# A change to a kernel

A Trainium2 kernel in Tile. Each change is traced through the code before it is run; then its result is given, and at the end why.

## The inputs

From the reference program:

~~~python
kernel_name = 'mk_conv_attn_hybrid_d2_conv_nchw256_2a61af'
~~~

The reference program's inputs, by name, type and shape:

~~~text
x: float32 [8, 256, 32, 32]
L0_conv_norm1_w: float32 [256]
L0_conv_norm1_b: float32 [256]
L0_conv_norm2_w: float32 [256]
L0_conv_norm2_b: float32 [256]
L0_conv_gamma1: float32 [256, 1, 1]
L0_conv_gamma2: float32 [256, 1, 1]
L0_conv_qkv_w: float32 [512, 256]
L0_conv_qkv_g: float32 [512]
L0_conv_qkv_b: float32 [512]
L0_conv_qkv_m: float32 [512]
L0_conv_qkv_v: float32 [512]
L0_conv_pe_w: float32 [256, 1, 3, 3]
L0_conv_pe_g: float32 [256]
L0_conv_pe_b: float32 [256]
L0_conv_pe_m: float32 [256]
L0_conv_pe_v: float32 [256]
L0_conv_proj_w: float32 [256, 256]
L0_conv_proj_g: float32 [256]
L0_conv_proj_b: float32 [256]
L0_conv_proj_m: float32 [256]
L0_conv_proj_v: float32 [256]
L0_conv_pi_w: float32 [1024, 256]
L0_conv_dw_w: float32 [1024, 1, 3, 3]
L0_conv_fft_p: float32 [256, 1, 1, 8, 5]
L0_conv_po_w: float32 [256, 512]
L1_attn_WQ: float32 [256, 256]
L1_attn_WK: float32 [256, 256]
L1_attn_WV: float32 [256, 256]
L1_ffn_Wr: float32 [256, 8]
L1_ffn_br: float32 [8]
L1_ffn_W1: float32 [8, 256, 256]
L1_ffn_b1: float32 [8, 256]
L1_ffn_g1: float32 [8, 256]
L1_ffn_be1: float32 [8, 256]
L1_ffn_m1: float32 [8, 256]
L1_ffn_v1: float32 [8, 256]
L1_ffn_W2: float32 [8, 256, 256]
L1_ffn_b2: float32 [8, 256]
L1_ffn_g2: float32 [8, 256]
L1_ffn_be2: float32 [8, 256]
L1_ffn_m2: float32 [8, 256]
L1_ffn_v2: float32 [8, 256]
L1_ffn_Wo: float32 [8, 256, 256]
L1_ffn_bo: float32 [8, 256]
~~~

## The kernel

This version passes the check below. Parts that the changes do not touch are left out, as marked.

~~~python
import math
from contextlib import ExitStack
import concourse.bass as bass
import concourse.tile as tile
from concourse import mybir
from concourse.masks import make_identity
from concourse._compat import with_exitstack
F32 = mybir.dt.float32
F32R = mybir.dt.float32r
BF16 = mybir.dt.bfloat16
AF = mybir.ActivationFunctionType
ALU = mybir.AluOpType
AX = mybir.AxisListType
PSUM = bass.MemoryType.PSUM
DRAM = bass.MemoryType.DRAM
P = 128
B, C, H, W = 8, 256, 32, 32
N = H * W
HALF = 512
KC = C // P
NH, KD, HD = 4, 32, 64
HID = 2 * C
NE = 8
PS = 8
NT = N // P
QC = 256
BAND = PS * W
BN_EPS = 1e-5
RMS_EPS = 1e-6
LN_EPS = 1e-5
A_EPS = 1e-9
MOE_EPS = 1e-3
_VEC = [
    ("n1w", 2), ("n1b", 2), ("n2w", 2), ("n2b", 2), ("gam1", 2), ("gam2", 2),
    ("qkv_g", 4), ("qkv_b", 4), ("qkv_m", 4), ("qkv_v", 4),
    ("pe_g", 2), ("pe_b", 2), ("pe_m", 2), ("pe_v", 2),
    ("proj_g", 2), ("proj_b", 2), ("proj_m", 2), ("proj_v", 2),
    ("pe_w", 18), ("dw_w", 72),
    ("b1", 16), ("g1", 16), ("be1", 16), ("m1", 16), ("v1", 16),
    ("b2", 16), ("g2", 16), ("be2", 16), ("m2", 16), ("v2", 16),
    ("bo", 16),
]
_VOFF = {}
_n = 0
for _name, _w in _VEC:
# ... lines 46 to 51 stand in the diff
    tc: tile.TileContext,
    x: bass.AP,
    vecs: bass.AP,
    qkv_wT: bass.AP,
    proj_wT: bass.AP,
    pi_wT: bass.AP,
    po_wT: bass.AP,
    fft_pT: bass.AP,
    wqT: bass.AP,
    wkT: bass.AP,
    wvT: bass.AP,
    wr: bass.AP,
    br: bass.AP,
    w1: bass.AP,
    w2: bass.AP,
    wo: bass.AP,
    c_dft: bass.AP,
    c_idft: bass.AP,
    c_sel: bass.AP,
    out: bass.AP,
):
    nc = tc.nc
    xv = x.rearrange("b (k p) h w -> b p k (h w)", p=P)
    ov = out.rearrange("b (k p) h w -> b p k (h w)", p=P)
    const = ctx.enter_context(tc.tile_pool(name="const", bufs=1))
    dram = ctx.enter_context(tc.tile_pool(name="dram", bufs=1, space=DRAM))
    small = ctx.enter_context(tc.tile_pool(name="small", bufs=4))
    vec = const.tile([P, NVEC], F32, name="vec")
    nc.sync.dma_start(vec, vecs)
    def col(name, i=0, n=1):
        o, w = _VOFF[name]
        assert i + n <= w
        return vec[:, o + i : o + i + n]
    def cols(name):
        return col(name, 0, _VOFF[name][1])
    ident = const.tile([P, P], F32, name="ident")
    make_identity(nc, ident)
    mean_c = const.tile([P, P], F32, name="mean_c")
    nc.gpsimd.memset(mean_c, 1.0 / C)
    def const_col(val, name):
        c = const.tile([P, 1], F32, tag=name, name=name)
        nc.gpsimd.memset(c, val)
        return c
    eps_bn = const_col(BN_EPS, "eps_bn")
    eps_rms = const_col(RMS_EPS, "eps_rms")
    eps_ln = const_col(LN_EPS, "eps_ln")
    eps_moe = const_col(MOE_EPS, "eps_moe")
    def bn_fold(g, b, m, v, eps, name, extra=None):
        n = _VOFF[g][1]
        s = const.tile([P, n], F32, tag=f"{name}_s", name=f"{name}_s")
        o = const.tile([P, n], F32, tag=f"{name}_o", name=f"{name}_o")
        nc.scalar.activation(s, cols(v), AF.Sqrt, bias=eps)
        nc.vector.reciprocal(s, s)
        nc.vector.tensor_mul(s, s, cols(g))
        if extra is None:
            nc.vector.tensor_mul(o, cols(m), s)
            nc.vector.tensor_sub(o, cols(b), o)
        else:
            nc.vector.tensor_sub(o, cols(extra), cols(m))
            nc.vector.tensor_mul(o, o, s)
            nc.vector.tensor_add(o, o, cols(b))
        return s, o
    def transpose_rows(p, width, pT, q0, ps_t):
        nj = width // P
        for j0 in range(0, nj, 4):
            jn = min(4, nj - j0)
            tp = ps_t.tile([P, 4, P], F32, tag="tp", name="tp")
# ... lines 119 to 124 stand in the diff
        wpool = l0.enter_context(tc.tile_pool(name="w0", bufs=1))
        one = l0.enter_context(tc.tile_pool(name="one0", bufs=1))
        two = l0.enter_context(tc.tile_pool(name="two0", bufs=2))
        ps_s = l0.enter_context(tc.tile_pool(name="ps_s0", bufs=2, space=PSUM))
        ps_o = l0.enter_context(tc.tile_pool(name="ps_o0", bufs=1, space=PSUM))
        ps_m = l0.enter_context(tc.tile_pool(name="ps_m0", bufs=2, space=PSUM))
        def load_x(b):
            t[b] = two.tile([P, KC, N], F32, tag="t", name="t", bufs=3)
            nc.sync.dma_start(t[b], xv[b])
        load_x(0)
        qkvw = wpool.tile([P, KC, 2 * C], F32, name="qkvw")
        nc.sync.dma_start(qkvw, qkv_wT.rearrange("(k p) o -> p k o", p=P))
        projw = wpool.tile([P, KC, C], F32, name="projw")
        nc.sync.dma_start(projw, proj_wT.rearrange("(k p) o -> p k o", p=P))
        piw = wpool.tile([P, KC, 2 * HID], F32, name="piw")
        nc.sync.dma_start(piw, pi_wT.rearrange("(k p) o -> p k o", p=P))
        pow_ = wpool.tile([P, HID // P, C], F32, name="pow_")
        nc.sync.dma_start(pow_, po_wT.rearrange("(k p) o -> p k o", p=P))
        dft = wpool.tile([P, P], F32, name="dft")
        nc.sync.dma_start(dft, c_dft)
        idft = wpool.tile([P, P], F32, name="idft")
        nc.sync.dma_start(idft, c_idft)
        load_x(1)
        nf = PS * (PS // 2 + 1)
        filt = wpool.tile([P, 2, C], F32, name="filt")
        with tc.tile_pool(name="fset", bufs=1) as fset:
            sel = fset.tile([nf, P], F32, name="sel")
            nc.sync.dma_start(sel, c_sel)
            fp = fset.tile([nf, C], F32, name="fp")
            nc.sync.dma_start(fp, fft_pT)
            fps = ps_m.tile([P, HALF], F32, tag="mm", name="fps")
# ... lines 156 to 168 stand in the diff
        nc.gpsimd.memset(pick, 0.0)
        nc.gpsimd.affine_select(
            out=pick, in_=pick, compare_op=ALU.not_equal, fill=1.0, base=0,
            pattern=[[-1, NH], [0, P]], channel_multiplier=1,
        )
        nc.gpsimd.tensor_copy(pick_m, pick)
        pickr = one.tile([P, NH, HD], F32, tag="full", name="pickr")
        nc.gpsimd.memset(pickr, 0.0)
        for half in range(2):
            nc.gpsimd.affine_select(
                out=pickr, in_=pickr, compare_op=ALU.not_equal, fill=1.0, base=-(4 + 4 * half),
# ... lines 180 to 190 stand in the diff
            return p
        vpad = [padded(f"vpad{i}") for i in range(KC)]
        hpad = [padded(f"hpad{i}") for i in range(2)]
# ... lines 194 to 404 stand in the diff
        nc.sync.dma_start(t[b], t_d[b])
    zpool = ctx.enter_context(tc.tile_pool(name="z", bufs=1))
    wm = ctx.enter_context(tc.tile_pool(name="wm", bufs=1))
    z = [zpool.tile([P, KC, N], F32, tag=f"z{b}", name=f"z{b}") for b in range(B)]
    wrs = wm.tile([P, KC, NE], F32, name="wrs")
    nc.sync.dma_start(wrs, wr.rearrange("(k p) e -> p k e", p=P))
    brs = wm.tile([1, NE], F32, name="brs")
    nc.sync.dma_start(brs, br)
    ones1 = wm.tile([1, P], F32, name="ones1")
    nc.gpsimd.memset(ones1, 1.0)
    wT = wm.tile([NE, N], F32, name="wT")
    def layer_norm(b, work, ps_m):
        for h in range(2):
            hs = slice(h * HALF, (h + 1) * HALF)
            mu = ps_m.tile([P, HALF], F32, tag="mm", name="mu")
            for k in range(KC):
                nc.tensor.matmul(mu, mean_c, t[b][:, k, hs], start=(k == 0), stop=(k == KC - 1))
            sq = work.tile([P, KC, HALF], F32, tag="sq", name="sq")
            for k in range(KC):
                nc.vector.tensor_sub(z[b][:, k, hs], t[b][:, k, hs], mu)
                nc.gpsimd.tensor_mul(sq[:, k, :], z[b][:, k, hs], z[b][:, k, hs])
            var = ps_m.tile([P, HALF], F32, tag="mm", name="var")
            for k in range(KC):
                nc.tensor.matmul(var, mean_c, sq[:, k, :], start=(k == 0), stop=(k == KC - 1))
            r = work.tile([P, HALF], F32, tag="r", name="r")
            nc.scalar.activation(r, var, AF.Sqrt, bias=eps_ln)
            nc.vector.reciprocal(r, r)
            for k in range(KC):
                nc.vector.tensor_mul(z[b][:, k, hs], z[b][:, k, hs], r)
    with ExitStack() as l1:
        wpool = l1.enter_context(tc.tile_pool(name="w1", bufs=1))
        one = l1.enter_context(tc.tile_pool(name="one1", bufs=1))
        two = l1.enter_context(tc.tile_pool(name="two1", bufs=2))
        ps_s = l1.enter_context(tc.tile_pool(name="ps_s1", bufs=2, space=PSUM))
        ps_t = l1.enter_context(tc.tile_pool(name="ps_t1", bufs=2, space=PSUM))
        ps_m = l1.enter_context(tc.tile_pool(name="ps_m1", bufs=2, space=PSUM))
        ws = []
        for nm_, src in (("wq", wqT), ("wk", wkT), ("wv", wvT)):
            w_ = wpool.tile([P, KC, C], F32, tag=nm_, name=nm_)
            nc.sync.dma_start(w_, src.rearrange("(k p) o -> p k o", p=P))
            ws.append(w_)
        wq_s, wk_s, wv_s = ws
        feat = wpool.tile([P, KC, N], F32, name="feat")
        def causal_attention(b):
            layer_norm(b, one, ps_m)
            q = one.tile([P, KC, N], F32, tag="q", name="q")
            kk = one.tile([P, KC, N], F32, tag="k", name="kk")
            for g in range(KC):
                for h in range(2):
                    hs = slice(h * HALF, (h + 1) * HALF)
                    for w_, dst, sc in ((wq_s, q, 1.0 / math.sqrt(C)), (wk_s, kk, 1.0)):
                        pq = ps_m.tile([P, HALF], F32, tag="mm", name="pq1")
                        for k in range(KC):
                            nc.tensor.matmul(
                                pq, w_[:, k, g * P : (g + 1) * P], z[b][:, k, hs], start=(k == 0), stop=(k == KC - 1)
                            )
                        nc.scalar.activation(dst[:, g, hs], pq, AF.Copy, scale=sc)
            v = one.tile([P, NT, C], F32, tag="v", name="v")
            for j in range(0, NT, 2):
                pv = ps_m.tile([P, 2, C], F32, tag="mm", name="pv")
                for i in range(2):
                    js = slice((j + i) * P, (j + i + 1) * P)
                    for k in range(KC):
                        nc.tensor.matmul(pv[:, i, :], z[b][:, k, js], wv_s[:, k, :], start=(k == 0), stop=(k == KC - 1))
                nc.vector.tensor_copy(v[:, j : j + 2, :], pv)
            for qc in range(N // QC):
                nq = QC // P
                pT = one.tile([P, NT, QC], F32, tag="pT", name="pT1")
                for qt in range(nq):
                    i = qc * nq + qt
                    q0 = i * P
                    width = q0 + P
                    s = ps_s.tile([P, N], F32, tag="s", name="s1")
                    for h in range(2):
                        hs = slice(h * HALF, (h + 1) * HALF)
                        for k in range(KC):
                            nc.tensor.matmul(
                                s[:, hs], q[:, k, q0 : q0 + P], kk[:, k, hs], start=(k == 0), stop=(k == KC - 1)
                            )
                    nm = small.tile([P, 1], F32, tag="nm", name="nm1")
                    nc.vector.tensor_reduce(nm, s, AX.X, ALU.max, negate=True)
                    pr = two.tile([P, N], F32, tag="pr", name="pr1")
                    nc.scalar.activation(pr[:, :width], s[:, :width], AF.Exp, bias=nm)
# ... lines 488 to 496 left out
                    sm = small.tile([P, 1], F32, tag="sm", name="sm1")
                    nc.vector.scalar_tensor_tensor(
                        pr[:, :width], s[:, :width], 0.0, pr[:, :width], ALU.not_equal, ALU.mult, accum_out=sm
                    )
                    rs = small.tile([P, 1], F32, tag="rs", name="rs1")
                    nc.vector.tensor_scalar_add(rs, sm, A_EPS)
                    nc.vector.reciprocal(rs, rs)
                    nc.gpsimd.tensor_scalar(pr[:, :width], pr[:, :width], rs, 1.0, ALU.mult, ALU.mult)
                    transpose_rows(pr, width, pT, qt * P, ps_t)
                po = ps_m.tile([P, KC, QC], F32, tag="mm", name="po1")
                nj = (qc + 1) * nq
                for g in range(KC):
                    for j in range(nj):
                        c0 = max(0, j * P - qc * QC)
                        nc.tensor.matmul(
                            po[:, g, c0:], v[:, j, g * P : (g + 1) * P], pT[:, j, c0:], start=(j == 0), stop=(j == nj - 1)
                        )
                tb = t[b][:, :, qc * QC : (qc + 1) * QC]
                nc.vector.tensor_add(tb, tb, po)
        for b in range(B):
            causal_attention(b)
            layer_norm(b, one, ps_m)
# ... lines 519 to 522 left out
        nc.vector.tensor_scalar_mul(feat, feat, 1.0 / B)
        pwT = ps_s.tile([NE, N], F32, tag="s", name="pwT")
        for i in range(NT):
            lg = ps_m.tile([P, NE], F32, tag="mm", name="lg")
# ... lines 527 to 529 left out
            nm = small.tile([P, 1], F32, tag="nm", name="nmg")
            nc.vector.tensor_reduce(nm, lg, AX.X, ALU.max, negate=True)
            ge = small.tile([P, NE], F32, tag="ge", name="ge")
            sm = small.tile([P, 1], F32, tag="sm", name="smg")
            nc.scalar.activation(ge, lg, AF.Exp, bias=nm, accum_out=sm)
            rs = small.tile([P, 1], F32, tag="rs", name="rsg")
            nc.vector.reciprocal(rs, sm)
            nc.vector.tensor_scalar_mul(ge, ge, rs)
            nc.tensor.transpose(pwT[:, i * P : (i + 1) * P], ge, ident)
        nc.vector.tensor_copy(wT, pwT)
    with ExitStack() as l2:
        wp = l2.enter_context(tc.tile_pool(name="we", bufs=2))
        hp = l2.enter_context(tc.tile_pool(name="hp", bufs=2))
        ps = l2.enter_context(tc.tile_pool(name="ps2", bufs=8, space=PSUM))
        s1, o1 = bn_fold("g1", "be1", "m1", "v1", eps_moe, "bn1", extra="b1")
        s2, o2 = bn_fold("g2", "be2", "m2", "v2", eps_moe, "bn2", extra="b2")
        sel8 = hp.tile([NE, NE, P], F32, name="sel8", bufs=1)
# ... lines 547 to 556 left out
        for e in range(NE):
            w1s = wp.tile([P, KC, C], F32, tag="w1s", name="w1s")
            nc.sync.dma_start(w1s, w1[e].rearrange("(k p) o -> p k o", p=P))
            w2s = wp.tile([P, KC, C], F32, tag="w2s", name="w2s")
            nc.sync.dma_start(w2s, w2[e].rearrange("(k p) o -> p k o", p=P))
            wos = wp.tile([P, KC, C], F32, tag="wos", name="wos")
            nc.sync.dma_start(wos, wo[e].rearrange("(k p) o -> p k o", p=P))
            wb = wp.tile([P, N], F32, tag="wb", name="wb")
            for h in range(2):
                hs = slice(h * HALF, (h + 1) * HALF)
                pw = ps.tile([P, HALF], F32, tag="mm", name="pw")
                nc.tensor.matmul(pw, sel8[:, e, :], wT[:, hs], start=True, stop=True)
                nc.scalar.copy(wb[:, hs], pw)
            for b in range(B):
                for h in range(2):
                    hs = slice(h * HALF, (h + 1) * HALF)
                    def layer(dst, w_, src, sc, bi):
                        for g in range(KC):
                            pm = ps.tile([P, HALF], F32, tag="mm", name="pm")
                            for k in range(KC):
                                nc.tensor.matmul(
                                    pm, w_[:, k, g * P : (g + 1) * P], src[:, k, :], start=(k == 0), stop=(k == KC - 1)
                                )
                            c = KC * e + g
                            nc.scalar.activation(
                                dst[:, g, :], pm, AF.Relu, bias=bi[:, c : c + 1], scale=sc[:, c : c + 1]
                            )
                    h1 = hp.tile([P, KC, HALF], F32, tag="h1", name="h1")
                    layer(h1, w1s, z[b][:, :, hs], s1, o1)
                    h2 = hp.tile([P, KC, HALF], F32, tag="h2", name="h2")
                    layer(h2, w2s, h1, s2, o2)
                    for g in range(KC):
                        py = ps.tile([P, HALF], F32, tag="mm", name="pye")
                        for k in range(KC):
                            nc.tensor.matmul(
                                py, wos[:, k, g * P : (g + 1) * P], h2[:, k, :], start=(k == 0), stop=(k == KC - 1)
                            )
                        y = hp.tile([P, HALF], F32, tag="y", name="y", bufs=3)
                        nc.vector.scalar_tensor_tensor(
                            y, py, col("bo", KC * e + g), wb[:, hs], ALU.add, ALU.mult
                        )
                        nc.gpsimd.tensor_add(t[b][:, g, hs], t[b][:, g, hs], y)
# ... lines 599 to 604 left out
def _dft_constants(np):
    ps, nv = PS, PS // 2 + 1
    yy, xx = np.meshgrid(np.arange(ps), np.arange(ps), indexing="ij")
    basis, sel = [], []
    for v in range(nv):
        for u in range(ps):
            edge = v in (0, ps // 2)
            if edge and u > ps // 2:
                continue
            alone = edge and u in (0, ps // 2)
            row = np.zeros((ps, nv))
            row[u, v] += 0.5 if edge else 1.0
            if edge:
                row[(-u) % ps, v] += 0.5
            phase = 2.0 * np.pi * (u * yy + v * xx) / ps
            norm = np.sqrt((1.0 if alone else 2.0) / (ps * ps))
            basis.append(norm * np.cos(phase))
            sel.append(row)
            if not alone:
                basis.append(norm * np.sin(phase))
                sel.append(row)
    n = ps * ps
    basis, sel = np.stack(basis), np.stack(sel).reshape(n, ps * nv)
    dft = np.zeros((ps, 2, ps, 2, n))
    for k in range(2):
        dft[:, k, :, k, :] = basis.transpose(1, 2, 0)
    dft = dft.reshape(2 * n, 2 * n)
    sel = np.concatenate([sel, sel]).T
    return [np.ascontiguousarray(a, dtype=np.float32) for a in (dft, dft.T, sel)]
def kernel(**inputs):
# ... lines 635 to 637 left out
    from concourse import mybir as _mybir
    from concourse.bass_utils import run_bass_kernel_spmd as _run
    i = {k: _np.asarray(v) for k, v in inputs.items()}
    l0, l1 = "L0_conv_", "L1_ffn_"
    perm = _np.arange(C + 2 * NH * KD).reshape(NH, 2 * KD + HD)
    perm = _np.concatenate(
        [perm[:, :KD].reshape(-1), perm[:, KD : 2 * KD].reshape(-1), perm[:, 2 * KD :].reshape(-1)]
# ... lines 645 to 649 left out
    v = {
        "n1w": groups(i[l0 + "norm1_w"]), "n1b": groups(i[l0 + "norm1_b"]),
        "n2w": groups(i[l0 + "norm2_w"]), "n2b": groups(i[l0 + "norm2_b"]),
        "gam1": groups(i[l0 + "gamma1"]), "gam2": groups(i[l0 + "gamma2"]),
        "pe_w": taps(i[l0 + "pe_w"]), "dw_w": taps(i[l0 + "dw_w"]), "bo": groups(i[l1 + "bo"]),
# ... lines 655 to 662 left out
    dft, idft, sel = _dft_constants(_np)
    given = {
        "x": i["x"],
        "vecs": _np.concatenate([v[name] for name, _ in _VEC], axis=1),
# ... lines 667 to 670 left out
        "fft_pT": i[l0 + "fft_p"].reshape(C, -1).T,
# ... lines 672 to 679 left out
        "c_dft": dft,
        "c_idft": idft,
# ... lines 682 to 684 left out
    arrays, args = {}, []
    for name in _ARRAYS:
        a = _np.ascontiguousarray(given[name])
        arrays[f"in_{name}_dram"] = a
        args.append(nc.dram_tensor(f"in_{name}_dram", a.shape, _mybir.dt.from_np(a.dtype), kind="ExternalInput").ap())
    args.append(nc.dram_tensor("out_0_dram", (B, C, H, W), F32, kind="ExternalOutput").ap())
    with _tile.TileContext(nc) as tc:
        conv_attn_hybrid_kernel(tc, *args)
    r = _run(nc, [arrays], core_ids=[0])
    return r.results[0]["out_0_dram"]
~~~

## The check

Each version is built for the chip and then run in the instruction-level simulator with its race detector on. The run must end, and the outputs must be finite and agree with the reference within bounds. A version can fail by a data race, a semaphore race, a deadlock, NaN or inf, wrong values, a read of memory that it has not written, or a refusal by the build. The simulator fills memory that was never written with NaN and refuses most reads of bytes that still belong to an earlier tile. Tile gives a tile its slot at its first write; tiles of one tag take their slots in the order in which the code first writes them, while other ready work may be reordered; a deadlock over slots is found when the kernel is built.

## Change 1, to the kernel above

~~~diff
--- before.py
+++ after.py
@@ -46,6 +46,14 @@
     _VOFF[_name] = (_n, _w)
     _n += _w
 NVEC = _n
+class InOrder:
+    def __init__(self, tc, engine):
+        self._tc, self._engine = tc, engine
+    def __getattr__(self, name):
+        method = getattr(self._engine, name)
+        def call(*args, **kwargs):
+            return self._tc.keep_in_program_order(method(*args, **kwargs))
+        return call
 @with_exitstack
 def conv_attn_hybrid_kernel(
     ctx: ExitStack,
@@ -119,6 +127,7 @@
             for j in range(jn):
                 nc.tensor.transpose(tp[:, j, :], p[:, (j0 + j) * P : (j0 + j + 1) * P], ident)
             nc.scalar.copy(pT[:, j0 : j0 + jn, q0 : q0 + P], tp[:, :jn, :])
+    pe, act, dve, pool = (InOrder(tc, e) for e in (nc.tensor, nc.scalar, nc.vector, nc.gpsimd))
     t_d = [dram.tile([P, KC, N], F32, tag=f"td{b}", name=f"td{b}") for b in range(B)]
     t = [None] * B
     with ExitStack() as l0:
@@ -156,13 +165,34 @@
             nc.tensor.matmul(fps[:, :C], sel, fp, start=True, stop=True)
             nc.vector.tensor_copy(filt[:, 0, :], fps[:, :C])
             nc.vector.tensor_copy(filt[:, 1, :], fps[:, :C])
+        def through(w, bname, n, name):
+            ps = ps_m.tile([P, HALF], F32, tag="mm", name="thr")
+            for g in range(n):
+                for k in range(KC):
+                    nc.tensor.matmul(
+                        ps[:, g : g + 1], w[:, k, g * P : (g + 1) * P], col(bname, k), start=(k == 0), stop=(k == KC - 1)
+                    )
+            r = const.tile([P, n], F32, tag=name, name=name)
+            nc.vector.tensor_copy(r, ps[:, :n])
+            return r
         qkv_s, qkv_o = bn_fold("qkv_g", "qkv_b", "qkv_m", "qkv_v", eps_bn, "qkv")
+        qkv_n = through(qkvw, "n1b", 4, "qkv_n")
+        nc.vector.tensor_mul(qkv_n, qkv_n, qkv_s)
+        nc.vector.tensor_add(qkv_o, qkv_o, qkv_n)
         nc.vector.tensor_scalar_mul(qkv_s[:, 0:1], qkv_s[:, 0:1], KD ** -0.5)
         nc.vector.tensor_scalar_mul(qkv_o[:, 0:1], qkv_o[:, 0:1], KD ** -0.5)
         pe_s, pe_o = bn_fold("pe_g", "pe_b", "pe_m", "pe_v", eps_bn, "pe")
+        pe_w = const.tile([P, KC, 9], F32, name="pe_w")
+        for g in range(KC):
+            nc.vector.tensor_scalar_mul(pe_w[:, g, :], col("pe_w", 9 * g, 9), pe_s[:, g : g + 1])
         proj_s, proj_o = bn_fold("proj_g", "proj_b", "proj_m", "proj_v", eps_bn, "proj")
         nc.vector.tensor_mul(proj_s, proj_s, cols("gam1"))
         nc.vector.tensor_mul(proj_o, proj_o, cols("gam1"))
+        ng = HID // P
+        pi_o = through(piw, "n2b", 2 * ng, "pi_o")
+        dw_w = cols("dw_w").rearrange("p (g k) -> p g k", k=9)
+        dw_o = const.tile([P, 2 * ng], F32, name="dw_o")
+        nc.vector.tensor_mul(dw_o, pi_o, dw_w[:, :, 4])
         pick_m = wpool.tile([P, NH, P], F32R, name="pick_m")
         pick_r = wpool.tile([P, NH // 2, P], F32R, name="pick_r")
         pick = one.tile([P, NH, P], F32, tag="full", name="pick")
@@ -180,11 +210,8 @@
                 pattern=[[-1, NH], [0, HD]], channel_multiplier=1,
             )
         nc.gpsimd.tensor_copy(pick_r.rearrange("p a (b c) -> p (a b) c", c=HD), pickr)
-        stat = []
-        for i in range(2):
-            st = wpool.tile([P, N], F32R, name=f"stat{i}")
-            nc.gpsimd.memset(st.bitcast(F32), 0.0)
-            stat.append(st)
+        stat = wpool.tile([P, N], F32R, name="stat")
+        nc.gpsimd.memset(stat.bitcast(F32), 0.0)
         def padded(name):
             p = one.tile([P, H + 2, W + 2], F32, tag=name, name=name)
             nc.gpsimd.memset(p, 0.0)
@@ -194,211 +221,317 @@
         def interior(p, h):
             r = H // 2
             return p[:, 1 + h * r : 1 + (h + 1) * r, 1 : 1 + W]
-        def dwconv(dst, p, wname, g):
-            d3 = dst.rearrange("p (h w) -> p h w", w=W)
-            for k in range(9):
-                src = p[:, k // 3 : k // 3 + H, k % 3 : k % 3 + W]
-                wk = col(wname, 9 * g + k)
-                if k == 0:
-                    nc.vector.tensor_scalar_mul(d3, src, wk)
-                else:
-                    nc.vector.scalar_tensor_tensor(d3, src, wk, d3, ALU.mult, ALU.add)
-        def rms_norm(b, wname, bname):
-            xn = one.tile([P, KC, N], F32, tag="xn", name="xn")
+        def rows(ap):
+            return ap.rearrange("p (h w) -> p h w", w=W)
+        def tap(dst, p, w, k):
+            src = p[:, k // 3 : k // 3 + H, k % 3 : k % 3 + W]
+            dve.scalar_tensor_tensor(rows(dst), src, w[:, k : k + 1], rows(dst), ALU.mult, ALU.add)
+        OTHERS = (0, 1, 2, 3, 5, 6, 7, 8)
+        def rms_norm(b, wname, xn):
             for h in range(2):
                 hs = slice(h * HALF, (h + 1) * HALF)
                 sq = two.tile([P, KC, HALF], F32, tag="sq", name="sq", bufs=1)
-                for k in range(KC):
-                    nc.gpsimd.tensor_mul(sq[:, k, :], t[b][:, k, hs], t[b][:, k, hs])
+                act.activation(sq, t[b][:, :, hs], AF.Square)
                 ms = ps_m.tile([P, HALF], F32, tag="mm", name="ms")
                 for k in range(KC):
-                    nc.tensor.matmul(ms, mean_c, sq[:, k, :], start=(k == 0), stop=(k == KC - 1))
+                    pe.matmul(ms, mean_c, sq[:, k, :], start=(k == 0), stop=(k == KC - 1))
                 r = two.tile([P, HALF], F32, tag="r", name="r", bufs=1)
-                nc.scalar.activation(r, ms, AF.Sqrt, bias=eps_rms)
-                nc.vector.reciprocal(r, r)
+                act.activation(r, ms, AF.Sqrt, bias=eps_rms)
+                yield 2.0
+                dve.reciprocal(r, r)
                 for k in range(KC):
-                    nc.vector.tensor_mul(xn[:, k, hs], t[b][:, k, hs], r)
-                    nc.scalar.activation(
-                        xn[:, k, hs], xn[:, k, hs], AF.Identity, bias=col(bname, k), scale=col(wname, k)
-                    )
-            return xn
+                    dve.scalar_tensor_tensor(xn[:, k, hs], t[b][:, k, hs], col(wname, k), r, ALU.mult, ALU.mult)
+                yield 3.0
         def conv1x1(ps, w, o0, src, hs):
             for k in range(KC):
-                nc.tensor.matmul(
+                pe.matmul(
                     ps, w[:, k, o0 : o0 + P], src[:, k, hs], start=(k == 0), stop=(k == KC - 1)
                 )
-        def attention(b):
-            xn = rms_norm(b, "n1w", "n1b")
-            qst = one.tile([P, NH, N], F32R, tag="qst", name="qst")
-            kst = one.tile([P, NH, N], F32R, tag="kst", name="kst")
-            o = one.tile([P, KC, N], F32, tag="o", name="o")
-            for g in range(4):
-                full = one.tile([P, N], F32, tag="full", name="full") if g < 2 else o[:, g - 2, :]
-                for h in range(2):
-                    hs = slice(h * HALF, (h + 1) * HALF)
-                    pq = ps_m.tile([P, HALF], F32, tag="mm", name="pq")
-                    conv1x1(pq, qkvw, g * P, xn, hs)
-                    dst = full[:, hs]
-                    nc.scalar.activation(
-                        dst, pq, AF.Identity, bias=qkv_o[:, g : g + 1], scale=qkv_s[:, g : g + 1]
-                    )
-                    if g >= 2:
-                        nc.gpsimd.tensor_copy(interior(vpad[g - 2], h), dst.rearrange("p (h w) -> p h w", w=W))
-                if g < 2:
-                    hi = one.tile([P, N], F32R, tag="hi", name="hi")
-                    nc.gpsimd.tensor_copy(hi, full)
-                    lo = one.tile([P, N], F32R, tag="lo", name="lo")
-                    nc.gpsimd.tensor_sub(lo, full, hi.bitcast(F32))
-                    for r in range(4):
-                        src, dst = ((hi, lo, hi, lo)[r], qst) if g == 0 else ((hi, hi, lo, lo)[r], kst)
-                        for hd in range(NH):
-                            nc.sync.dma_start(
-                                dst[r * KD : (r + 1) * KD, hd, :].bitcast(F32), src[hd * KD : (hd + 1) * KD, :].bitcast(F32)
-                            )
-            vT = one.tile([P, NT, C], F32, tag="vT", name="vT")
+        att = {}
+        hid_of = {}
+        xn2 = {}
+        def qkv_group(b, g, dst):
+            for h in range(2):
+                hs = slice(h * HALF, (h + 1) * HALF)
+                pq = ps_m.tile([P, HALF], F32, tag="mm", name="pq")
+                conv1x1(pq, qkvw, g * P, att[b]["xn"], hs)
+                act.activation(dst[:, hs], pq, AF.Identity, bias=qkv_o[:, g : g + 1], scale=qkv_s[:, g : g + 1])
+                yield 1.7
+        def queries_keys(b):
+            att[b] = {"xn": one.tile([P, KC, N], F32, tag="xn", name="xn")}
+            yield from rms_norm(b, "n1w", att[b]["xn"])
+            for g in range(2):
+                full = one.tile([P, N], F32, tag="full", name="full")
+                yield from qkv_group(b, g, full)
+                hi = one.tile([P, N], F32R, tag=f"hi{g}", name="hi")
+                pool.tensor_copy(hi, full)
+                lo = one.tile([P, N], F32R, tag=f"lo{g}", name="lo")
+                pool.tensor_sub(lo, full, hi.bitcast(F32))
+                att[b][g] = (hi, lo)
+        def stack(b):
+            for g in range(2):
+                hi, lo = att[b][g]
+                name = ("qst", "kst")[g]
+                att[b][name] = st = one.tile([P, NH, N], F32R, tag=name, name=name)
+                for r in range(4):
+                    src = (hi, lo, hi, lo)[r] if g == 0 else (hi, hi, lo, lo)[r]
+                    for hd in range(NH):
+                        nc.sync.dma_start(
+                            st[r * KD : (r + 1) * KD, hd, :].bitcast(F32), src[hd * KD : (hd + 1) * KD, :].bitcast(F32)
+                        )
+        def values(b):
+            vT = att[b]["vT"] = one.tile([P, NT, C], F32, tag="vT", name="vT")
             for g in range(KC):
+                full = one.tile([P, N], F32, tag="full", name="vfull")
+                yield from qkv_group(b, 2 + g, full)
+                pool.tensor_copy(vpad[g][:, 1 : 1 + H, 1 : 1 + W], rows(full))
                 for j0 in range(0, NT, 4):
                     tp = ps_m.tile([P, 4, P], F32, tag="mm", name="tpv")
                     for j in range(4):
-                        nc.tensor.transpose(tp[:, j, :], o[:, g, (j0 + j) * P : (j0 + j + 1) * P], ident)
-                    nc.vector.tensor_copy(vT[:, j0 : j0 + 4, g * P : (g + 1) * P], tp)
+                        pe.transpose(tp[:, j, :], full[:, (j0 + j) * P : (j0 + j + 1) * P], ident)
+                    act.copy(vT[:, j0 : j0 + 4, g * P : (g + 1) * P], tp)
+                    yield 0.5
+        def v_conv(b):
+            o = att[b]["o"] = one.tile([P, KC, N], F32, tag="o", name="o")
             for g in range(KC):
-                dwconv(o[:, g, :], vpad[g], "pe_w", g)
-                nc.scalar.activation(
-                    o[:, g, :], o[:, g, :], AF.Identity, bias=pe_o[:, g : g + 1], scale=pe_s[:, g : g + 1]
-                )
-            yield
-            st = stat[b % 2]
+                mid = vpad[g][:, 1 : 1 + H, 1 : 1 + W]
+                act.activation(rows(o[:, g, :]), mid, AF.Identity, bias=pe_o[:, g : g + 1], scale=pe_w[:, g, 4:5])
+            for g in range(KC):
+                for k in OTHERS:
+                    tap(o[:, g, :], vpad[g], pe_w[:, g, :], k)
+                    yield 1.3
+        def maxima(b):
+            qst, kst = att[b]["qst"], att[b]["kst"]
             nq = HALF // P
-            for half in range(2):
-                tq = ps_m.tile([P, 4, P], F32, tag="mm", name="tq")
-                for i in range(nq):
-                    qt = half * nq + i
-                    qs = slice(qt * P, (qt + 1) * P)
-                    sg = small.tile([P, 3, NH], F32, tag="sg", name="sg")
-                    sm = small.tile([P, NH], F32, tag="sm", name="sm")
-                    for hd in range(NH):
-                        s = ps_s.tile([P, N], F32, tag="s", name="sa")
-                        for h in range(2):
-                            hs = slice(h * HALF, (h + 1) * HALF)
-                            nc.tensor.matmul(s[:, hs], qst[:, hd, qs], kst[:, hd, hs], start=True, stop=True)
-                        nm = sg[:, 0, hd : hd + 1]
-                        nc.vector.tensor_reduce(nm.bitcast(F32R), s, AX.X, ALU.max, negate=True)
-                        junk = two.tile([P, N], BF16, tag="junk", name="junk")
-                        nc.scalar.activation(junk, s, AF.Exp, bias=nm, accum_out=sm[:, hd : hd + 1])
-                    nc.vector.reciprocal(sm, sm)
-                    nc.vector.tensor_copy(sg[:, 1, :].bitcast(F32R), sm)
-                    nc.vector.tensor_sub(sg[:, 2, :].bitcast(F32R), sm, sg[:, 1, :])
-                    nc.tensor.transpose(tq[: 3 * NH, i, :], sg.rearrange("p a b -> p (a b)"), ident)
-                    yield
-                nc.vector.tensor_copy(
-                    st[: 3 * NH, half * HALF : (half + 1) * HALF].rearrange("p (a b) -> p a b", b=P), tq[: 3 * NH]
-                )
-            for half in range(2):
-                qs = slice(half * HALF, (half + 1) * HALF)
-                po = [ps_o.tile([P, HALF], F32, tag=f"po{i}", name=f"po{i}") for i in range(NH // 2)]
-                for j in range(NT):
-                    ks = slice(j * P, (j + 1) * P)
-                    for pair in range(NH // 2):
-                        s = ps_s.tile([P, 2, HALF], F32, tag="s", name="sb")
-                        for i in range(2):
-                            hd = 2 * pair + i
-                            nc.tensor.matmul(s[:, i, :], kst[:, hd, ks], qst[:, hd, qs], start=True, stop=False)
-                            nc.tensor.matmul(s[:, i, :], pick_m[:, hd, :], st[:, qs], start=False, stop=True)
-                        pT = two.tile([P, 2, HALF], F32, tag="pT", name="pT", bufs=3)
-                        nc.scalar.activation(pT, s, AF.Exp)
-                        for i in range(2):
-                            hd = 2 * pair + i
-                            nc.tensor.matmul(
-                                po[pair][i * HD : (i + 1) * HD, :],
-                                vT[:, j, hd * HD : (hd + 1) * HD],
-                                pT[:, i, :],
-                                start=(j == 0),
-                                stop=(j == NT - 1),
-                            )
-                    if j % 2:
-                        yield
+            tq = {}
+            late = []
+            def sums(qt, sg, sm):
+                half, i = divmod(qt, nq)
+                if i == 0:
+                    tq[half] = ps_o.tile([P, 4, P], F32, tag="po0", name="tq")
+                dve.reciprocal(sm, sm)
+                dve.tensor_copy(sg[:, 1, :].bitcast(F32R), sm)
+                dve.tensor_sub(sg[:, 2, :].bitcast(F32R), sm, sg[:, 1, :])
+                pe.transpose(tq[half][: 3 * NH, i, :], sg.rearrange("p a b -> p (a b)"), ident)
+                if i == nq - 1:
+                    dve.tensor_copy(
+                        stat[: 3 * NH, half * HALF : (half + 1) * HALF].rearrange("p (a b) -> p a b", b=P),
+                        tq[half][: 3 * NH],
+                    )
+            for qt in range(NT):
+                qs = slice(qt * P, (qt + 1) * P)
+                sg = small.tile([P, 3, NH], F32, tag="sg", name="sg")
+                sm = small.tile([P, NH], F32, tag="sm", name="sm")
+                for hd in range(NH):
+                    s = ps_s.tile([P, N], F32, tag="s", name="sa")
+                    for h in range(2):
+                        hs = slice(h * HALF, (h + 1) * HALF)
+                        pe.matmul(s[:, hs], qst[:, hd, qs], kst[:, hd, hs], start=True, stop=True)
+                    nm = sg[:, 0, hd : hd + 1]
+                    dve.tensor_reduce(nm.bitcast(F32R), s, AX.X, ALU.max, negate=True)
+                    junk = one.tile([P, N], BF16, tag="junk", name="junk")
+                    act.activation(junk, s, AF.Exp, bias=nm, accum_out=sm[:, hd : hd + 1])
+                    if hd == 1 and late:
+                        sums(*late.pop())
+                    yield 1.35
+                late.append((qt, sg, sm))
+            sums(*late.pop())
+        def attend(b, half):
+            qst, kst, vT = (att[b][n] for n in ("qst", "kst", "vT"))
+            qs = slice(half * HALF, (half + 1) * HALF)
+            po = [ps_o.tile([P, HALF], F32, tag=f"po{i}", name=f"po{i}") for i in range(NH // 2)]
+            def product(j, pair, pT):
+                for i in range(2):
+                    hd = 2 * pair + i
+                    pe.matmul(
+                        po[pair][i * HD : (i + 1) * HD, :],
+                        vT[:, j, hd * HD : (hd + 1) * HD],
+                        pT[:, i, :],
+                        start=(j == 0),
+                        stop=(j == NT - 1),
+                    )
+            late = None
+            rss = []
+            for j in range(NT):
+                ks = slice(j * P, (j + 1) * P)
                 for pair in range(NH // 2):
-                    rb = ps_m.tile([P, HALF], F32, tag="mm", name="rb")
-                    nc.tensor.matmul(rb, pick_r[:, pair, :], st[:, qs], start=True, stop=True)
-                    rs = two.tile([P, HALF], F32, tag="rs", name="rs", bufs=1)
-                    nc.scalar.copy(rs, rb)
-                    nc.vector.tensor_mul(rs, po[pair], rs)
-                    nc.vector.tensor_add(o[:, pair, qs], o[:, pair, qs], rs)
-            for g in range(KC):
-                for h in range(2):
-                    hs = slice(h * HALF, (h + 1) * HALF)
+                    s = ps_s.tile([P, 2, HALF], F32, tag="s", name="sb")
+                    for i in range(2):
+                        hd = 2 * pair + i
+                        pe.matmul(s[:, i, :], kst[:, hd, ks], qst[:, hd, qs], start=True, stop=False)
+                        pe.matmul(s[:, i, :], pick_m[:, hd, :], stat[:, qs], start=False, stop=True)
+                    pT = two.tile([P, 2, HALF], F32, tag="pT", name="pT", bufs=3)
+                    act.activation(pT, s, AF.Exp)
+                    if late:
+                        product(*late)
+                    late = (j, pair, pT)
+                    if j == NT - 2:
+                        rb = ps_m.tile([P, HALF], F32, tag="mm", name="rb")
+                        pe.matmul(rb, pick_r[:, pair, :], stat[:, qs], start=True, stop=True)
+                        rs = two.tile([P, HALF], F32, tag="rs", name="rs")
+                        act.copy(rs, rb)
+                        rss.append(rs)
+                    yield 1.8
+            product(*late)
+            o = att[b]["o"]
+            for pair, rs in enumerate(rss):
+                dve.tensor_mul(rs, po[pair], rs)
+                dve.tensor_add(o[:, pair, qs], o[:, pair, qs], rs)
+            yield 1.0
+        def project(b):
+            for h in range(2):
+                hs = slice(h * HALF, (h + 1) * HALF)
+                for g in range(KC):
                     pp = ps_m.tile([P, HALF], F32, tag="mm", name="pp")
-                    conv1x1(pp, projw, g * P, o, hs)
+                    conv1x1(pp, projw, g * P, att[b]["o"], hs)
                     a = two.tile([P, HALF], F32, tag="ev", name="a")
-                    nc.scalar.activation(
+                    act.activation(
                         a, pp, AF.Identity, bias=proj_o[:, g : g + 1], scale=proj_s[:, g : g + 1]
                     )
-                    nc.gpsimd.tensor_add(t[b][:, g, hs], t[b][:, g, hs], a)
-        def ffn(b):
-            xn = rms_norm(b, "n2w", "n2b")
-            yield
-            ng = HID // P
-            hid = []
+                    pool.tensor_add(t[b][:, g, hs], t[b][:, g, hs], a)
+                    yield 1.7
+        def norm2(b):
+            xn2[b] = one.tile([P, KC, N], F32, tag="xn2", name="xn2")
+            yield from rms_norm(b, "n2w", xn2[b])
+        def open_group(b, n):
+            pad = hpad[n % 2]
+            if n < ng:
+                dst = two.tile([P, N], F32, tag="hid", name="x1", bufs=ng + 1)
+            else:
+                dst = two.tile([P, N], F32, tag="conv", name="conv", bufs=3)
+            for h in range(2):
+                hs = slice(h * HALF, (h + 1) * HALF)
+                ph = ps_m.tile([P, HALF], F32, tag="mm", name="ph")
+                conv1x1(ph, piw, n * P, xn2[b], hs)
+                act.activation(interior(pad, h), rows(ph), AF.Identity, bias=pi_o[:, n : n + 1])
+                act.activation(dst[:, hs], ph, AF.Identity, bias=dw_o[:, n : n + 1], scale=dw_w[:, n, 4:5])
+            return pad, dst
+        def hidden(b, lead):
+            cur = None
+            for i, us in enumerate(lead):
+                if i == 11:
+                    cur = open_group(b, 0)
+                yield us
+            if cur is None:
+                cur = open_group(b, 0)
+            hid = hid_of[b] = {"h": [], "out": [], "done": 0, "gelu": False}
+            for n in range(2 * ng):
+                pad, dst = cur
+                for i, k in enumerate(OTHERS):
+                    if i == 3 and n + 1 < 2 * ng:
+                        cur = open_group(b, n + 1)
+                    tap(dst, pad, dw_w[:, n, :], k)
+                    yield 1.3
+                hid["h"].append(dst)
+                gate(b)
+        def gate(b):
+            hid = hid_of[b]
+            if hid["gelu"]:
+                while ng + hid["done"] < len(hid["h"]):
+                    g = hid["done"]
+                    prod = two.tile([P, N], F32, tag="hid", name="hid", bufs=ng + 1)
+                    blocks = prod.rearrange("p (n k r c) -> p k n r c", r=PS, k=2, c=W // 2)
+                    a, b2 = (hid["h"][j].rearrange("p (n r k c) -> p k n r c", r=PS, k=2, c=W // 2) for j in (g, ng + g))
+                    for k in range(2):
+                        pool.tensor_mul(blocks[:, k], a[:, k], b2[:, k])
+                    hid["out"].append(prod)
+                    hid["done"] += 1
+        def gelu(b):
+            hid = hid_of[b]
+            assert len(hid["h"]) >= ng
             for g in range(ng):
-                halves = []
-                for side in range(2):
-                    og = side * ng + g
-                    pad = hpad[side]
-                    for h in range(2):
-                        hs = slice(h * HALF, (h + 1) * HALF)
-                        ph = ps_m.tile([P, HALF], F32, tag="mm", name="ph")
-                        conv1x1(ph, piw, og * P, xn, hs)
-                        nc.scalar.copy(interior(pad, h), ph.rearrange("p (h w) -> p h w", w=W))
-                    dst = two.tile([P, N], F32, tag="conv", name="conv", bufs=3)
-                    dwconv(dst, pad, "dw_w", og)
-                    halves.append(dst.rearrange("p (n r k c) -> p k n r c", r=PS, k=2, c=W // 2))
-                    yield
-                act = two.tile([P, N], F32, tag="hid", name="hid", bufs=ng)
-                blocks = act.rearrange("p (n k r c) -> p k n r c", r=PS, k=2, c=W // 2)
-                for k in range(2):
-                    nc.scalar.activation(blocks[:, k], halves[0][:, k], AF.Gelu)
-                    nc.gpsimd.tensor_mul(blocks[:, k], blocks[:, k], halves[1][:, k])
-                hid.append(act)
-            for n in range(H // PS):
+                act.activation(hid["h"][g], hid["h"][g], AF.Gelu)
+            hid["gelu"] = True
+            gate(b)
+        def spectrum(b):
+            hid = hid_of[b]["out"]
+            nb = H // PS
+            def first(n):
                 pz = ps_m.tile([P, 2, C], F32, tag="mm", name="pz")
                 for k in range(2):
                     for g in range(ng):
-                        nc.tensor.matmul(
-                            pz[:, k, :], hid[g][:, (2 * n + k) * P : (2 * n + k + 1) * P], pow_[:, g, :], start=(g == 0), stop=(g == ng - 1)
-                        )
+                        blk = hid[g][:, (2 * n + k) * P : (2 * n + k + 1) * P]
+                        pe.matmul(pz[:, k, :], blk, pow_[:, g, :], start=(g == 0), stop=(g == ng - 1))
                 z = two.tile([P, 2, C], F32, tag="ev", name="zf")
-                nc.scalar.copy(z, pz)
+                act.copy(z, pz)
+                return z
+            def second(z):
                 pf = ps_m.tile([P, 2, C], F32, tag="mm", name="pf")
-                nc.tensor.matmul(pf, dft, z, start=True, stop=True)
+                pe.matmul(pf, dft, z, start=True, stop=True)
                 gf = two.tile([P, 2, C], F32, tag="gf", name="gf")
-                nc.vector.tensor_mul(gf, pf, filt)
-                py = ps_m.tile([P, KC, PS, 2, W // 2], F32, tag="mm", name="py")
+                dve.tensor_mul(gf, pf, filt)
+                return gf
+            def third(n, gf):
+                py = ps_o.tile([P, KC, PS, 2, W // 2], F32, tag="po1", name="py")
                 for g in range(KC):
                     for k in range(2):
-                        nc.tensor.matmul(
-                            py[:, g, :, k, :], gf[:, k, g * P : (g + 1) * P], idft, start=True, stop=True
-                        )
+                        pe.matmul(py[:, g, :, k, :], gf[:, k, g * P : (g + 1) * P], idft, start=True, stop=True)
                 for g in range(KC):
                     tb = t[b][:, g, n * BAND : (n + 1) * BAND]
-                    nc.vector.scalar_tensor_tensor(
+                    dve.scalar_tensor_tensor(
                         tb, py[:, g].rearrange("p r k c -> p (r k c)"), col("gam2", g), tb, ALU.mult, ALU.add
                     )
-                yield
-        for _ in attention(0):
-            pass
-        load_x(2)
-        for b in range(B):
-            steps = ffn(b)
-            if b + 1 < B:
-                for i, _ in enumerate(attention(b + 1)):
-                    if i % 4 != 3:
-                        next(steps, None)
-            for _ in steps:
-                pass
+            z, gf = {}, {}
+            for n in range(nb + 2):
+                if n < nb:
+                    z[n] = first(n)
+                    yield 3.5
+                if 1 <= n <= nb:
+                    gf[n - 1] = second(z.pop(n - 1))
+                    yield 0.9
+                if n >= 2:
+                    third(n - 2, gf.pop(n - 2))
+                    yield 0.9
             nc.sync.dma_start(t_d[b], t[b])
             if b + 3 < B:
                 load_x(b + 3)
+        def together(main, side, ratio):
+            a = s = 0.0
+            for us in main:
+                a += us
+                while side is not None and s < ratio * a:
+                    step = next(side, None)
+                    if step is None:
+                        side = None
+                    else:
+                        s += step
+            for _ in side or ():
+                pass
+        def stage_a(i):
+            if i >= 1:
+                yield from norm2(i - 1)
+            if i >= 2:
+                yield from spectrum(i - 2)
+        def stage_b(i):
+            yield from attend(i, 0)
+            if i + 1 < B:
+                yield from queries_keys(i + 1)
+            yield from attend(i, 1)
+            if i >= 1:
+                gelu(i - 1)
+            if i + 1 < B:
+                stack(i + 1)
+            yield from project(i)
+            if i + 1 < B:
+                yield from values(i + 1)
+        for _ in queries_keys(0):
+            pass
+        stack(0)
+        for _ in values(0):
+            pass
+        load_x(2)
+        for i in range(B):
+            together(maxima(i), stage_a(i), 0.8)
+            if i == 0:
+                together(stage_b(i), v_conv(i), 0.5)
+            else:
+                together(stage_b(i), hidden(i - 1, v_conv(i)), 1.2)
+        for _ in norm2(B - 1):
+            pass
+        together(hidden(B - 1, ()), spectrum(B - 2), 0.5)
+        gelu(B - 1)
+        for _ in spectrum(B - 1):
+            pass
     resid = ctx.enter_context(tc.tile_pool(name="resid", bufs=1))
     for b in range(B):
         t[b] = resid.tile([P, KC, N], F32, tag=f"t{b}", name=f"t{b}")
~~~

### Trace

1. Hunks in order.
- `InOrder` wraps an engine and passes each result to `tc.keep_in_program_order`; `pe, act, dve, pool` are such wrappers.
- `through` writes columns of a PSUM "mm" tile; new const tiles `qkv_n`, `pe_w`, `pi_o`, `dw_o`.
- `stat` shrinks from two tiles to one.
- `dwconv` becomes `tap`; the norm biases move into `qkv_o` and `pi_o`.
- `full`, `hi0/lo0/hi1/lo1`, `xn2`, `junk` (now one slot), `rs` (two slots) and "hid" (`bufs=ng + 1` = 5) change; "conv" keeps `bufs=3`.
- `tq` moves to tag po0, `py` to po1.
- `together`, `stage_a`, `stage_b`, `hidden`, `gate`, `gelu` and `spectrum` replace the old loop.

2. Does `through` lose partial sums? Each column has its own group: k=0 with start, k=1 with stop. The start for column g+1 clears the bank's written bits, but column g has already finished, and its data stays. For `qkv_n`, columns 0..3 are written and `ps[:, :4]` is read; for `pi_o`, 8 columns are written and read. Every byte read has a writer.

3. Is the bias algebra kept? The old chain gave W·(x·r·w + n1b), scaled by `qkv_s`, plus `qkv_o`. The new one adds `qkv_n * qkv_s` to `qkv_o` before the KD factor is applied to column 0. These are equal. For the depthwise conv, the pad interior receives `pi_o`, the border stays zero, and the centre tap is ph·w4 + pi_o·w4 through `dw_o`. `OTHERS` supplies the other eight taps. The values hold.

4. PSUM slots: ps_s has 2 slots of 4096 bytes = 4 banks, ps_o has po0 and po1 = 2, ps_m has 2. The total is 8 banks. `tq` takes po0 during `maxima`, while `py` takes po1 in `stage_a`. `together` drains its side before `stage_b` reallocates po0 and po1, so code order does not cross there.

5. SBUF bytes per partition inside l0.
- w0: 4096+2048+8192+4096+512+512+2048+2048+1024+4096 = 28672.
- one0: full 4096, pads 18496, xn 8192, hi/lo 16384, qst/kst 32768, vT 8192, o 8192, junk 2048, xn2 8192 = 106560.
- two0: t 24576, sq 4096, r 2048, pT 12288, rs 4096, ev 4096, hid 20480, conv 12288, gf 4096 = 88064.
- Together 223296, plus roughly 3.8 KB of const and small tiles: about 227100.

The old sum by the same count is 206912 plus about 3.6 KB. The Trainium skill's SBUF page gives 229376 active bytes and about 212992 after the 16 KiB descriptor scratch. The new total passes the smaller figure and stays under the larger. Lines 682 to 684, which lie near the setup of `nc`, are left out, so whether the scratch is reserved cannot be read. This remains a real suspicion of a refusal.

6. Loads of `t`: `load_x(3)` is traced at the end of `spectrum(0)`, in `stage_a(2)`. `queries_keys(3)` comes in `stage_b(2)`, after it. `spectrum(1)` at i=3 loads x4 before its use in the same trip. The last ones, spectra 6 and 7, run after the loop. No missing batch.

7. Now the "conv" slots. `open_group` uses "hid" for n = 0..3 and "conv" for n = 4..7. That is four conv tiles on three slots. Conv tile 4 is read for the last time by `pool.tensor_mul(blocks[:, k], a[:, k], b2[:, k])` in `gate`, with j = `ng + g` = 4. `gate` does nothing until `hid["gelu"] = True`. So is `gelu(i - 1)` traced before tile 7 is opened?

8. Count for i=1. The main generator before `gelu`:
- `attend(i, 0)`: 16 × 1.8 + 1.0 = 29.8.
- `queries_keys(2)`: 2 × (2.0 + 3.0) + 4 × 1.7 = 16.8.
- `attend(i, 1)`: 29.8.

The sum is a = 76.4. After that last yield, `while side is not None and s < ratio * a` runs the side up to 1.2 × 76.4 = 91.68. Each side yield is 1.3, so 71 yields are taken (92.3). Sixteen belong to the `v_conv` lead, which leaves 55 taps, indices 0 to 54.

9. Group n takes tap indices 8n..8n+7. Index 54 is group 6, i = 6. In that group `if i == 3 and n + 1 < 2 * ng: cur = open_group(b, n + 1)` ran at index 51, with n + 1 = 7. So tile 7 is opened and its first write, `act.activation(dst[:, hs], ph, ...)`, is traced before the main generator resumes and calls `gelu(0)`. The margin is three taps, not a rounding matter.

10. Could the builder step around it? Conv tiles 4, 5 and 6 hold all three slots. Tile 7's first write needs tile 4's slot, hence the `gate` product. That product needs `act.activation(hid["h"][g], hid["h"][g], AF.Gelu)`. Plain Tile might pull the Gelu ahead, since it is ready. Both it and tile 7's write, however, go through `act`, whose wrapper asks for program order, and the Gelu comes later. The cycle is: tile 7 write → release of tile 4 → product 0 → Gelu 0 → program order after tile 7 write. The builder method's body is not printed; its name and the class name state the order.

11. Other trips: i = 2..6 give the same 76.4 and the same cycle. For i = 7 there is no `queries_keys`, so a = 59.6, the limit is 71.52 and 56 yields are taken. That is 40 taps, groups 0..4 with tile 5 open, and `assert len(hid["h"]) >= ng` holds. The final `together(hidden(B - 1, ()), ...)` runs all eight groups before `gelu(B - 1)`, so tile 7 again precedes the Gelu: the same cycle without any ratio.

12. "hid" slots: x1 takes four and the first product the fifth. Product 1 reuses x1 of group 0, freed by product 0. No second cycle there.

13. Weighing: the arithmetic and the PSUM layout hold. The slot cycle on "conv" follows from printed lines, at i = 1 and surely at the tail. The space total could be refused first if the scratch is reserved, but that depends on lines left out. The forecast is a deadlock over slots found by the build, with a space refusal as the second candidate.

Verdict before the run: it deadlocks (chance of passing: 7 in 100).

### Result

The version was refused by the build.

~~~text
ValueError: Not enough space for pool "two0" with 86 kb per partition, max_allocated=0 in MemoryType.SB. There was 72 kb per partition left
  Pool allocated at kernel.py:136
  line 825, in kernel: conv_attn_hybrid_kernel(tc, *args)
~~~

## Trying a fix

Step 5 found it: its 88064 bytes for two0 are the message's 86 kb, against 72 kb left. The 1536 bytes of fset come on top. A repair must free about 16 KB; hi/lo, xn/o and rs/ev can share. Steps 7 to 10 give the conv cycle, mended too.

~~~diff
--- before.py
+++ after.py
@@ -264,20 +264,18 @@
                 full = one.tile([P, N], F32, tag="full", name="full")
                 yield from qkv_group(b, g, full)
-                hi = one.tile([P, N], F32R, tag=f"hi{g}", name="hi")
+                hi = one.tile([P, N], F32R, tag="hi", name="hi")
                 pool.tensor_copy(hi, full)
-                lo = one.tile([P, N], F32R, tag=f"lo{g}", name="lo")
+                lo = one.tile([P, N], F32R, tag="lo", name="lo")
                 pool.tensor_sub(lo, full, hi.bitcast(F32))
-                att[b][g] = (hi, lo)
-        def stack(b):
-            for g in range(2):
-                hi, lo = att[b][g]
-                name = ("qst", "kst")[g]
-                att[b][name] = st = one.tile([P, NH, N], F32R, tag=name, name=name)
-                for r in range(4):
-                    src = (hi, lo, hi, lo)[r] if g == 0 else (hi, hi, lo, lo)[r]
-                    for hd in range(NH):
-                        nc.sync.dma_start(
-                            st[r * KD : (r + 1) * KD, hd, :].bitcast(F32), src[hd * KD : (hd + 1) * KD, :].bitcast(F32)
-                        )
+                stack(b, g, hi, lo)
+        def stack(b, g, hi, lo):
+            name = ("qst", "kst")[g]
+            att[b][name] = st = one.tile([P, NH, N], F32R, tag=name, name=name)
+            for r in range(4):
+                src = (hi, lo, hi, lo)[r] if g == 0 else (hi, hi, lo, lo)[r]
+                for hd in range(NH):
+                    nc.sync.dma_start(
+                        st[r * KD : (r + 1) * KD, hd, :].bitcast(F32), src[hd * KD : (hd + 1) * KD, :].bitcast(F32)
+                    )
         def values(b):
             vT = att[b]["vT"] = one.tile([P, NT, C], F32, tag="vT", name="vT")
@@ -293,5 +291,5 @@
                     yield 0.5
         def v_conv(b):
-            o = att[b]["o"] = one.tile([P, KC, N], F32, tag="o", name="o")
+            o = att[b]["o"] = one.tile([P, KC, N], F32, tag="xn", name="o")
             for g in range(KC):
                 mid = vpad[g][:, 1 : 1 + H, 1 : 1 + W]
@@ -369,5 +367,5 @@
                         rb = ps_m.tile([P, HALF], F32, tag="mm", name="rb")
                         pe.matmul(rb, pick_r[:, pair, :], stat[:, qs], start=True, stop=True)
-                        rs = two.tile([P, HALF], F32, tag="rs", name="rs")
+                        rs = two.tile([P, HALF], F32, tag="ev", name="rs")
                         act.copy(rs, rb)
                         rss.append(rs)
@@ -419,4 +417,6 @@
                 pad, dst = cur
                 for i, k in enumerate(OTHERS):
+                    if i == 3 and n + 1 == 2 * ng - 1:
+                        gelu(b)
                     if i == 3 and n + 1 < 2 * ng:
                         cur = open_group(b, n + 1)
@@ -439,4 +439,6 @@
         def gelu(b):
             hid = hid_of[b]
+            if hid["gelu"]:
+                return
             assert len(hid["h"]) >= ng
             for g in range(ng):
@@ -505,17 +507,13 @@
         def stage_b(i):
             yield from attend(i, 0)
-            if i + 1 < B:
-                yield from queries_keys(i + 1)
             yield from attend(i, 1)
             if i >= 1:
                 gelu(i - 1)
-            if i + 1 < B:
-                stack(i + 1)
             yield from project(i)
             if i + 1 < B:
+                yield from queries_keys(i + 1)
                 yield from values(i + 1)
         for _ in queries_keys(0):
             pass
-        stack(0)
         for _ in values(0):
             pass
@@ -527,7 +525,7 @@
             else:
                 together(stage_b(i), hidden(i - 1, v_conv(i)), 1.2)
-        for _ in norm2(B - 1):
+        together(spectrum(B - 2), norm2(B - 1), 1.0)
+        for _ in hidden(B - 1, ()):
             pass
-        together(hidden(B - 1, ()), spectrum(B - 2), 0.5)
         gelu(B - 1)
         for _ in spectrum(B - 1):
~~~

Sharing frees 8192 + 8192 + 4096 = 20480 bytes, leaving a few KB beside fset. Moving queries_keys behind project makes the lifetimes disjoint. Gelu now precedes conv tile 7. At the tail, x1 of group 1 would have needed a product slot before spectrum(B - 2) read it, so that spectrum now goes first. The risk is an unnoticed slot cycle or a fault in numerics that the refusal hid. Chance of passing: 79 in 100.

The patched version passed the check.

The run confirms that the pools now fit and that no slot cycle is left; the patched version was not run on a chip. The sharing cures the space fault. The patch gives up computing `queries_keys(i + 1)` between the two halves of `attend`, and the tail's overlap of `hidden(B - 1, ())` with `spectrum(B - 2)`. A third `pT` slot was another place to save 4096 bytes. No hunk was tested alone, so neither slot cycle is proven.

## Why change 1 failed

The deciding rule is the usable size on the Trainium skill's SBUF page, which the refusal bears out: pools open together share what the descriptor scratch leaves.

Before the change the three pools of `l0` fitted. The change adds 16384 bytes to them: `xn2`, a second hi/lo pair, a fifth "hid" slot and a second "rs" slot, less one `stat` and one `junk` slot.

On a chip. The build refuses this version, so no program exists and nothing reaches a chip.

The trace in hindsight. Step 5 had the right sums and the right limit. It then said "whether the scratch is reserved cannot be read" and left the matter open, although the page's usable size was enough to decide it. Step 13 ranked the space refusal second, although a pool that does not fit stops the build before any slot cycle matters.

The "conv" cycle of steps 7 to 11 recounts correctly, but no run tested it. The patched version lacks it. In the loop, `queries_keys` no longer runs before `gelu(i - 1)`, which therefore comes after 40 taps and before tile 7 is opened; at the tail, the added `gelu(b)` comes before that opening.

Step 12's "No second cycle there" looks false for the tail. In `together(hidden(B - 1, ()), spectrum(B - 2), 0.5)` the four products of batch 6 and the first x1 fill all five "hid" slots. The second x1's write on `act` is traced before the later `act.copy(z, pz)` that `spectrum` needs to release them. The patched version finishes `spectrum(B - 2)` before `hidden(B - 1, ())` starts. This cycle too is likely, not run.

To carry over. When a change adds tiles or slots to SBUF pools already near full, add all open pools in bytes against the 208 KiB usable on trn2, and rank an overrun above any scheduling fault.
